# A change to a kernel

A Trainium2 kernel in Tile for eight cores. Each change is traced through the code before it is run; then its result is given, and at the end why.

## The inputs

From the reference program:

~~~python
kernel_name = 'mk_sandwich_d1_jaxref_r8_d90a60'
_drawn_inputs = setup_float32
def setup_float32(seed: int=0):
    np.random.seed(seed)
    _w = jnp.asarray
    def _L0_attn_setup():
        import jax, jax.numpy as jnp
        import numpy as np
        B, S, D = (2, 256, 128)
        H, P = (16, 64)
        NUM_OUT = 128
        key = jax.random.key(0)
        ks = jax.random.split(key, 9)
        sc = 0.05
        return {'x': jax.random.normal(ks[0], (B, S, D), jnp.float32), 'q_w': jax.random.normal(ks[1], (H, P, D), jnp.float32) * sc, 'q_b': jax.random.normal(ks[2], (H, 1, P), jnp.float32) * sc, 'k_w': jax.random.normal(ks[3], (H, P, D), jnp.float32) * sc, 'k_b': jax.random.normal(ks[4], (H, 1, P), jnp.float32) * sc, 'v_w': jax.random.normal(ks[5], (H, P, D), jnp.float32) * sc, 'v_b': jax.random.normal(ks[6], (H, 1, P), jnp.float32) * sc, 'l_w': jax.random.normal(ks[7], (NUM_OUT, P * H), jnp.float32) * sc, 'l_b': jax.random.normal(ks[8], (1, NUM_OUT), jnp.float32) * sc}
    _L0_attn_in = _L0_attn_setup()
    def _L0_ffn_setup():
        import jax, jax.numpy as jnp
        import numpy as np
        B, S, D, FF, E, L = (8, 256, 128, 512, 16, 4)
        def _unipool_layer(xt, router, W1, W2):
            logits = xt @ router
            probs = jax.nn.softmax(logits, axis=-1)
            w = jnp.max(probs, axis=-1)
            idx = jnp.argmax(probs, axis=-1)
            def body(acc, params):
                w1, w2, i = params
                h = jax.nn.silu(xt @ w1) @ w2
                sel = jnp.where(idx == i, w, 0.0)
                return (acc + sel[:, None] * h, None)
            out, _ = jax.lax.scan(body, jnp.zeros_like(xt), (W1, W2, jnp.arange(W1.shape[0])))
            return out
        key = jax.random.key(0)
        k0, k1, k2, k3 = jax.random.split(key, 4)
        x = jax.random.normal(k0, (B, S, D), dtype=jnp.float32)
        routers = jax.random.normal(k1, (L, D, E), dtype=jnp.float32) * 0.02
        W1 = jax.random.normal(k2, (E, D, FF), dtype=jnp.float32) * 0.02
        W2 = jax.random.normal(k3, (E, FF, D), dtype=jnp.float32) * 0.02
        return {'x': x, 'routers': routers, 'W1': W1, 'W2': W2}
    _L0_ffn_in = _L0_ffn_setup()
    _d = {'L0_attn_x': _L0_attn_in['x'], 'L0_attn_q_w': _L0_attn_in['q_w'], 'L0_attn_q_b': _L0_attn_in['q_b'], 'L0_attn_k_w': _L0_attn_in['k_w'], 'L0_attn_k_b': _L0_attn_in['k_b'], 'L0_attn_v_w': _L0_attn_in['v_w'], 'L0_attn_v_b': _L0_attn_in['v_b'], 'L0_attn_l_w': _L0_attn_in['l_w'], 'L0_attn_l_b': _L0_attn_in['l_b'], 'L0_ffn_routers': _L0_ffn_in['routers'], 'L0_ffn_W1': _L0_ffn_in['W1'], 'L0_ffn_W2': _L0_ffn_in['W2']}
    _x0 = _d['L0_attn_x']
    _d['L0_attn_x'] = jax.random.normal(jax.random.fold_in(jax.random.key(0), 1), (4, 512, 128), dtype=_x0.dtype)
    del _x0
    return _d
def setup_float32(seed=0):
    import zlib
    import numpy as np
    out = dict(_drawn_inputs(seed))
    spreads = {}
    factors = {'L0_attn_q_b': 8.0,
     'L0_attn_k_b': 3.369,
     'L0_ffn_routers': 8.0,
     'L0_ffn_W1': 8.0,
     'L0_ffn_W2': 8.0}
    for name, (base, spread) in spreads.items():
        noise = np.random.default_rng([zlib.crc32(name.encode()), seed]).standard_normal(out[name].shape)
        drawn = base * np.exp(spread * noise) if base else spread * noise
        out[name] = jnp.asarray(drawn.astype(out[name].dtype))
    for name, factor in factors.items():
        out[name] = (out[name] * factor).astype(out[name].dtype)
    return out
def setup_inputs():
    return {k: jnp.asarray(v).astype(jnp.bfloat16) for k, v in setup_float32(0).items()}
~~~

## The kernel

This version passes the check below. Parts that the changes do not touch are left out, as marked.

~~~python
from concourse import bass, mybir
from concourse.libnrt import (
    PhysicalAddress,
    get_dma_mask_from_physical,
    logical_to_physical_core_id,
)
from concourse.kernels.custom_comms.operand import DstId, remote_transfer
from concourse.masks import make_identity
F32 = mybir.dt.float32
F32R = mybir.dt.float32r
BF = mybir.dt.bfloat16
F16 = mybir.dt.float16
I32 = mybir.dt.int32
A = mybir.ActivationFunctionType
ALU = mybir.AluOpType
X = mybir.AxisListType.X
PSUM = bass.MemoryType.PSUM
def input_shard_spec():
    return {
        "L0_attn_x": (("core_a", "core_b"), None, None),
        "L0_attn_q_w": ("hbm", None, None),
        "L0_attn_k_w": ("hbm", None, None),
        "L0_attn_v_w": ("hbm", None, None),
        "L0_attn_q_b": ("hbm", None, None),
        "L0_attn_k_b": ("hbm", None, None),
        "L0_attn_v_b": ("hbm", None, None),
# ... lines 27 to 33 stand in the diff
    for i in range(n):
        nc.vector.bn_stats(out=st[:, i, :], in_=x[:, i, :])
    for i in range(n):
# ... lines 37 to 45 stand in the diff
    ps = arm.pa.phys
    free = get_dma_mask_from_physical(ps, pd) & ~taken
    mine = [e for e in range(16) if free >> e & 1][:n_engines]
    assert len(mine) == n_engines
    pa = PhysicalAddress.from_phys(pd)
    return [DstId(rid=pa.rid, pnc=pa.pnc)], sum(1 << e for e in mine)
def kernel(tc, ins, outs):
    nc = tc.nc
    x_in = ins["L0_attn_x"]
    out = outs[0]
    with tc.sbuf_pool(name="per", bufs=1) as per, tc.manual_schedule():
        xb = per.tile([128, 4, 128], BF, name="xb")
        nc.sync.dma_start(out=xb[:].rearrange("p (h j) d -> p h j d", h=2),
                          in_=x_in[:, :, :].rearrange("b (h p j) d -> p (b h) j d", h=2, p=128))
        wq = per.tile([128, 4, 128], BF, name="wq")
        wk = per.tile([128, 4, 128], BF, name="wk")
# ... lines 62 to 75 stand in the diff
        for i in range(4):
            e = slice(4 * i, 4 * i + 4)
            nc.sync.dma_start(out=W[:, e, 0:512], in_=ins["L0_ffn_W1"][e, :, :].rearrange("e d f -> d e f"))
            for c in range(4):
                nc.sync.dma_start(out=W[:, e, 512 + c * 128 : 640 + c * 128], in_=ins["L0_ffn_W2"][e, c * 128 : c * 128 + 128, :].rearrange("e p d -> p e d"))
        mhalf = per.tile([128, 4], F32, name="mhalf")
        nc.vector.memset(mhalf[:], -0.5)
        idf = per.tile([128, 128], F32, name="idf")
# ... lines 84 to 110 stand in the diff
            xh = at.tile([128, 512], BF, name="xh")
# ... lines 112 to 154 stand in the diff
                qh, ql, kh, kl = qks[p]
                kc = slice(kt * 128, kt * 128 + 128)
                ss = ps_s(), ps_s()
                for i, (kk, qq) in enumerate(((kh, qh), (kl, qh), (kh, ql))):
                    for s, lo in zip(ss, (0, 64)):
                        nc.tensor.matmul(s[:], kk[lo : lo + 64, kc], qq[lo : lo + 64, :], start=(i == 0), stop=(i == 2))
                nm = at.tile([128, 2], F32, name="nm", tag="nm", bufs=4)
                z = at.tile([128, 2], F32, name="z", tag="z", bufs=4)
                es = [at.tile([128, 512], F32R, name="e", tag="e", bufs=8) for _ in ss]
                for i, s in enumerate(ss):
                    nc.vector.tensor_reduce(out=nm[:, i : i + 1], in_=s[:], op=ALU.max, axis=X, negate=True)
                    nc.scalar.activation(out=es[i][:], in_=s[:], func=A.Exp, bias=nm[:, i : i + 1], accum_out=z[:, i : i + 1])
                st[g] = (z, es)
            def vscale(g):
                p, kt = divmod(g, 4)
# ... lines 170 to 227 stand in the diff
            for arm in tc.SwitchCoreId([mybir.EngineType.Pool], n=512):
                rank = arm.logical % 8
                h = rank & 1
# ... lines 231 to 238 stand in the diff
                    taken |= mask
                    tr.append(remote_transfer(dst_ids=ids, dma_engine_mask=mask, remote_sem=cc.sems[0].sem, src=src, dst=dst))
# ... lines 241 to 261 stand in the diff
            cc.remote_dma_broadcast_einops(every[:], yb[:].rearrange("p j d -> p (j d)"), remote_sem=cc.sems[0], repeat="R p f -> S p R f")
            cc.wait_inc(cc.sems[0], 16, acquire=[every[:]])
        ov = out[:, :, :].rearrange("b (h p j) d -> p (b h) (j d)", h=2, p=128)
        nc.sync.dma_start(out=ov[:, 0:4, :], in_=every[:, 0:4, :])
        nc.scalar.dma_start(out=ov[:, 4:8, :], in_=every[:, 4:8, :])
def moe_consts(tc, nc, per, idf):
    c = {}
    ones = per.tile([128, 128], BF, name="c_ones")
    nc.gpsimd.memset(ones[:], 1.0)
    su = per.tile([128, 128], BF, name="c_su")
    nc.gpsimd.memset(su[:], 1.0)
    nc.gpsimd.affine_select(out=su[:], in_=su[:], pattern=[[1, 128]], base=0, channel_multiplier=-1,
                            compare_op=ALU.is_gt, fill=0.0)
    m4 = per.tile([128, 128], BF, name="c_m4")
    nc.gpsimd.tensor_scalar(out=m4[:], in0=idf[:], scalar1=-4096.0, scalar2=None, op0=ALU.mult)
    idh = per.tile([128, 128], F16, name="c_idh")
    nc.gpsimd.tensor_copy(idh[:], idf[:])
    onesh = per.tile([128, 128], F16, name="c_onesh")
    nc.gpsimd.memset(onesh[:], 1.0)
    ti = per.tile([128, 512], I32, name="c_ti")
    ce = per.tile([1, 16], BF, name="c_ce")
    nc.gpsimd.iota(ti[0:1, 0:16], pattern=[[256, 16]], base=2048, channel_multiplier=0)
    nc.gpsimd.tensor_copy(ce[:], ti[0:1, 0:16])
    desc = per.tile([128, 16], F32, name="c_desc")
    nc.gpsimd.iota(ti[:, 0:16], pattern=[[-1, 16]], base=16, channel_multiplier=0)
    nc.gpsimd.tensor_copy(desc[:], ti[:, 0:16])
    krow = per.tile([128, 512], F16, name="c_krow")
    nc.gpsimd.iota(ti[:].rearrange("p (e i) -> p e i", i=C), pattern=[[256, 16], [1, C]], base=-2048, channel_multiplier=0)
    nc.gpsimd.tensor_copy(krow[:], ti[:])
    pi = per.tile([128, 2], I32, name="c_pi")
    nc.gpsimd.iota(pi[:, 0:1], pattern=[[0, 1]], base=0, channel_multiplier=1)
    nc.vector.tensor_scalar(out=pi[:, 1:2], in0=pi[:, 0:1], scalar1=31, scalar2=None, op0=ALU.bitwise_and)
    pf = per.tile([128, 3], F32, name="c_pf")
    nc.vector.tensor_copy(pf[:, 0:2], pi[:])
    nc.vector.tensor_tensor(out=pf[:, 2:3], in0=pf[:, 0:1], in1=pf[:, 1:2], op=ALU.subtract)
    kcol = per.tile([128, 4], F32, name="c_kcol")
    for g in range(4):
        nc.vector.scalar_tensor_tensor(out=kcol[:, g : g + 1], in0=pf[:, 2:3], scalar=8.0, in1=pf[:, 1:2], op0=ALU.mult, op1=ALU.add)
        nc.vector.tensor_scalar(out=kcol[:, g : g + 1], in0=kcol[:, g : g + 1], scalar1=1024.0 * g - 2048.0, scalar2=None, op0=ALU.add)
    o32 = per.tile([128, 128], BF, name="c_o32")
    nc.gpsimd.memset(o32[:], 1.0 / 32)
    cb = per.tile([1, 16], BF, name="c_cb")
    nc.gpsimd.memset(cb[:], -33.0 / 64)
    srow = per.tile([128, 8, 16], F32, name="c_srow")
    kaddr = per.tile([128, 8], F32, name="c_kaddr")
    irow = per.tile([128, 32], F32, name="c_irow")
    nc.gpsimd.iota(ti[:, 0:128].rearrange("p (s e) -> p s e", e=16), pattern=[[1, 8], [0, 16]], base=0, channel_multiplier=0)
    nc.gpsimd.tensor_copy(srow[:], ti[:, 0:128].rearrange("p (s e) -> p s e", e=16))
    nc.gpsimd.iota(ti[:, 0:8], pattern=[[32, 8]], base=32 - 2048, channel_multiplier=0)
    nc.gpsimd.tensor_copy(kaddr[:], ti[:, 0:8])
    nc.gpsimd.iota(ti[:, 0:32], pattern=[[1, 32]], base=0, channel_multiplier=0)
    nc.gpsimd.tensor_copy(irow[:], ti[:, 0:32])
    magic = per.tile([128, 16], F32, name="c_magic")
    nc.vector.memset(magic[:], 12582912.0)
    c.update(ones=ones, su=su, m4=m4, idh=idh, onesh=onesh, ce=ce, desc=desc, krow=krow, kcol=kcol, magic=magic, o32=o32, cb=cb, srow=srow, kaddr=kaddr, irow=irow)
    return c
def moe(tc, nc, xt, W, wr, idf, cst, xout, nlayers=4):
    with tc.sbuf_pool(name="moe", bufs=1) as mp, tc.tile_pool(name="mps", bufs=1, space=PSUM) as pp:
        def sb(shape, dt, name, bufs=2):
            return mp.tile(shape, dt, name=name, tag=name, bufs=bufs)
        def pz(shape=(128, 512)):
            return pp.tile(list(shape), F32, name="pz", tag="pz", bufs=3)
        def mm(out, lhsT, rhs, start, stop, **kw):
            nc.tensor.matmul(out, lhsT, rhs, start=start, stop=stop, skip_group_check=True, **kw)
        px = pp.tile([128, 256], F32, name="pXT", tag="pXT")
        for t in range(2):
            nc.tensor.transpose(px[:, t * 128 : t * 128 + 128], xt[:, t, :], idf[:])
        xTh = sb([128, 256], BF, "xTh")
        xTl = sb([128, 256], F16, "xTl")
        nc.scalar.copy(xTh[:], px[:, 0:256])
        nc.vector.tensor_tensor(out=xTl[:], in0=px[:, 0:256], in1=xTh[:], op=ALU.subtract)
        xkh = sb([128, 2, 128], BF, "xkh")
        xkl = sb([128, 2, 128], F16, "xkl")
        nc.scalar.copy(xkh[:], xt[:])
        nc.vector.tensor_tensor(out=xkl[:], in0=xt[:], in1=xkh[:], op=ALU.subtract)
        wprev = None
        pending = None
        for l in range(nlayers):
            pr = pp.tile([128, 512], F32, name="pR", tag="pR")
            pkb = pr[:, 256:512]
            pl = pr[:, 0:32].rearrange("p (t e) -> p t e", t=2)
            pk = pr[:, 32:64].rearrange("p (t e) -> p t e", t=2)
            pc = pr[:, 64:80]
            pkc = pr[:, 80:82]
            for t in range(2):
                c = slice(t * 128, t * 128 + 128)
# ... lines 348 to 352 left out
            for t in range(2):
                nc.vector.scalar_tensor_tensor(out=ew[:, t, :], in0=pl[:, t, :], scalar=mx[:, t : t + 1], in1=cst["desc"][:], op0=ALU.is_equal, op1=ALU.mult)
# ... lines 355 to 357 left out
            nc.vector.tensor_tensor(out=raw[:], in0=cst["desc"][:].unsqueeze(1).to_broadcast([128, 2, 16]),
                                    in1=m2[:].unsqueeze(2).to_broadcast([128, 2, 16]), op=ALU.is_equal)
            d = sb([128, 2, 16], F32, "d")
            nc.vector.tensor_tensor(out=d[:], in0=pl, in1=mx[:].unsqueeze(2).to_broadcast([128, 2, 16]), op=ALU.subtract)
            if pending is not None:
                pending()
            for t in range(2):
                mm(pk[:, t, :], cst["ones"][0:1, :], cst["ce"][:], t == 0, False)
            for t in range(2):
                mm(pk[:, t, :], cst["m4"][:], raw[:, t, :], False, False)
                if t:
                    mm(pk[:, t, :], cst["ones"][:], raw[:, 0, :], False, False)
                mm(pk[:, t, :], cst["su"][:], raw[:, t, :], False, True)
            mm(pc, cst["ones"][0:1, :], cst["cb"][:], True, False)
            for t in range(2):
                mm(pc, cst["o32"][:], raw[:, t, :], False, t == 1)
            key = sb([128, 2], F32, "key")
            nc.vector.tensor_reduce(out=key[:], in_=pk, op=ALU.min, axis=X)
            P = sb([128, 2, 768], BF, "P")
            for t in range(2):
                nc.vector.tensor_scalar(out=P[:, t, 0:512], in0=cst["krow"][:], scalar1=key[:, t : t + 1], scalar2=None, op0=ALU.is_equal)
            gh = pz()
            gl = pz()
            for (gg, src) in ((gh, xkh), (gl, xkl)):
                for t in range(2):
                    mm(gg[:], src[:, t, :], P[:, t, 0:512], t == 0, t == 1)
            xgh = sb([128, 768], BF, "xgh")
            xgl = sb([128, 768], F16, "xgl")
            nc.scalar.copy(xgh[:, 0:512], gh[:])
            nc.scalar.copy(xgl[:, 0:512], gl[:])
            cm = sb([128, 16], F32, "cm")
            nc.vector.tensor_scalar(out=cm[:], in0=pc, scalar1=-31.0 / 64, scalar2=12582912.0, op0=ALU.max, op1=ALU.add)
            ov = sb([128, 16], F32, "ov")
            nc.vector.tensor_tensor_scan(out=ov[:], data0=cm[:], data1=cst["magic"][:], initial=0.0, op0=ALU.add, op1=ALU.subtract)
            ovb = ov[:].unsqueeze(1).to_broadcast([128, 8, 16])
            le = sb([128, 8, 16], F32, "le")
            nc.vector.tensor_tensor(out=le[:], in0=ovb, in1=cst["srow"][:], op=ALU.is_le)
            es = sb([128, 8], F32, "es")
            nc.vector.tensor_reduce(out=es[:], in_=le[:], op=ALU.add, axis=X)
            off = sb([1, 8], I32, "off")
            nc.vector.tensor_scalar(out=off[:], in0=es[0:1, :], scalar1=15.0, scalar2=512.0, op0=ALU.min, op1=ALU.mult)
            dgk = sb([128, 2, 128], F16, "dgk")
            for t in range(2):
                nc.vector.tensor_scalar(out=dgk[:, t, :], in0=cst["idh"][:], scalar1=key[:, t : t + 1], scalar2=None, op0=ALU.mult)
            nc.vector.tensor_tensor(out=le[:], in0=ovb, in1=le[:], op=ALU.mult)
# ... lines 403 to 405 left out
            nc.vector.scalar_tensor_tensor(out=kc[:], in0=ox[:], scalar=-32.0, in1=cst["kaddr"][:], op0=ALU.mult, op1=ALU.add)
            nc.vector.scalar_tensor_tensor(out=kc[:], in0=es[:], scalar=256.0, in1=kc[:], op0=ALU.mult, op1=ALU.add)
            kro = sb([128, 8, 32], F16, "kro")
            nc.vector.tensor_tensor(out=kro[:], in0=kc[:].unsqueeze(2).to_broadcast([128, 8, 32]),
                                    in1=cst["irow"][:].unsqueeze(1).to_broadcast([128, 8, 32]), op=ALU.add)
# ... lines 411 to 413 left out
            _, offs = nc.values_load_multi_w_load_instructions(
                off[0:1, :], engines=[mybir.EngineType.Pool], min_val=0, max_val=15 * 512,
                skip_runtime_bounds_check_because="clamped to [0, 15*512] by the min above; a count of experts is not negative")
# ... lines 417 to 422 left out
            if wprev is not None:
                nc.gpsimd.tensor_tensor(out=d[:], in0=d[:], in1=wprev[:].unsqueeze(2).to_broadcast([128, 2, 16]), op=ALU.mult)
            def gate_a():
                nc.scalar.activation(out=th[:], in_=d[:], func=A.Tanh, scale=0.5)
                nc.gpsimd.tensor_scalar(out=dn[:], in0=th[:], scalar1=-1.0, scalar2=1.0, op0=ALU.mult, op1=ALU.add)
            def gate_b():
                nc.vector.reciprocal(dn[:], dn[:])
                nc.vector.scalar_tensor_tensor(out=dn[:], in0=th[:], scalar=1.0, in1=dn[:], op0=ALU.add, op1=ALU.mult)
                nc.vector.tensor_reduce(out=w[:], in_=dn[:], op=ALU.add, axis=X)
                nc.vector.reciprocal(w[:], w[:])
            S = sb([128, 6, 256], BF, "S")
            kb = sb([128, 256], F16, "kb")
            kcc = sb([128, 2], F32, "kcc")
            def sel_row():
                mm(pkb, cst["onesh"][:], dgk[:].rearrange("p g c -> p (g c)"), True, True)
                nc.scalar.copy(kb[:], pkb)
            def sel_col():
                for g in range(2):
                    mm(pkc[:, g : g + 1], kro[0:1, 4 * g : 4 * g + 4, :].rearrange("p s i -> p (s i)"), cst["onesh"][0:1, 0:1], True, True)
                nc.scalar.copy(kcc[:], pkc)
            def selector(g):
                kcl = cst["kcol"][:, g : g + 1] if g < 4 else kcc[:, g - 4 : g - 3]
                nc.vector.tensor_scalar(out=S[:, g, :], in0=kb[:], scalar1=kcl, scalar2=None, op0=ALU.is_equal)
# ... lines 446 to 448 left out
            def w1(g):
                z = pz()
                for s in range(4):
                    for c in range(4):
                        o = z[:, (s * 4 + c) * 32 : (s * 4 + c) * 32 + 32]
                        cols = slice(g * 128 + s * 32, g * 128 + s * 32 + 32)
                        lw = wts(g, s)[:, c * 128 : c * 128 + 128]
                        mm(o, lw, xgh[:, cols], s == 0 and c == 0, False)
                        mm(o, lw, xgl[:, cols], False, True)
                hf = sb([128, 512], F32, "hf", 3)
                hh = sb([128, 512], BF, "hh", 4)
                hl = sb([128, 512], F16, "hl", 4)
                nc.scalar.activation(out=hh[:], in_=z[:], func=A.Silu)
                nc.scalar.activation(out=hf[:], in_=z[:], func=A.Silu)
                nc.vector.tensor_tensor(out=hl[:], in0=hf[:], in1=hh[:], op=ALU.subtract)
                hs[g] = (hh, hl)
            yh = sb([128, 6, 128], BF, "yh")
            yl = sb([128, 6, 128], F16, "yl")
            def w2(g):
                y = pp.tile([128, 128], F32, name="y", tag="y", bufs=2)
# ... lines 469 to 473 left out
                nc.scalar.copy(yh[:, g, :], y[:])
                nc.vector.tensor_tensor(out=yl[:, g, :], in0=y[:], in1=yh[:, g, :], op=ALU.subtract)
            last = l == nlayers - 1
            pXT = pp.tile([128, 256], F32, name="pXT", tag="pXT")
            pXk = pp.tile([128, 256], F32, name="pXk", tag="pXk")
            def scatter(g):
# ... lines 480 to 482 left out
                for t in range(2):
                    c = slice(t * 128, t * 128 + 128)
# ... lines 485 to 487 left out
            def gather_ov():
                gv = pz()
                k = 0
                for (o, src) in ((0, xkh), (256, xkl)):
                    for t in range(2):
                        mm(gv[:, o : o + 256], src[:, t, :], P[:, t, 512:768], k == 0, t == 1)
                        k += 1
                nc.scalar.copy(xgh[:, 512:768], gv[:, 0:256])
# ... lines 496 to 525 left out
            if last:
                for t in range(2):
                    nc.vector.tensor_scalar(out=xout[:, t, :], in0=pXk[:, t * 128 : t * 128 + 128], scalar1=w[:, t : t + 1], scalar2=None, op0=ALU.mult)
            else:
                xTh = sb([128, 256], BF, "xTh")
                xTl = sb([128, 256], F16, "xTl")
                nc.scalar.copy(xTh[:], pXT[:])
                nc.vector.tensor_tensor(out=xTl[:], in0=pXT[:], in1=xTh[:], op=ALU.subtract)
                xkh = sb([128, 2, 128], BF, "xkh")
                xkl = sb([128, 2, 128], F16, "xkl")
                for t in range(2):
                    src = pXk[:, t * 128 : t * 128 + 128]
                    nc.scalar.activation(out=xkh[:, t, :], in_=src, func=A.Copy, scale=w[:, t : t + 1])
                def pending(pXk=pXk, xkl=xkl, xkh=xkh, w=w):
                    for t in range(2):
                        nc.vector.scalar_tensor_tensor(out=xkl[:, t, :], in0=pXk[:, t * 128 : t * 128 + 128], scalar=w[:, t : t + 1],
                                                       in1=xkh[:, t, :], op0=ALU.mult, op1=ALU.subtract)
                wprev = w
~~~

## The check

Each version is built for the chip and then run in the instruction-level simulator with its race detector on. The run must end, and the outputs must be finite and agree with the reference within bounds. A version can fail by a data race, a semaphore race, a deadlock, NaN or inf, wrong values, a read of memory that it has not written, or a refusal by the build. The simulator fills memory that was never written with NaN and refuses most reads of bytes that still belong to an earlier tile. Tile gives a tile its slot at its first write; tiles of one tag take their slots in the order in which the code first writes them, while other ready work may be reordered; a deadlock over slots is found when the kernel is built. The race detector takes semaphore waits and drains, with what follows from them, as order. Queue order serves between TensorE's matmuls and transposes, except in the row-tile case below; on another engine it does not order a compute instruction's write after an earlier compute instruction's read, whatever the distance. It also counts as data races, when nothing orders them, two engines on one PSUM bank and 32-partition quadrant, reads included; two matmuls from different row tiles of one tiling mode into one bank and quadrant; and two Pool instructions in which different Q7 cores both read or both write the same 16 partitions, the cores being counted from each operand's start partition. A wait on an engine's compute instruction covers its earlier compute instructions. Most reads of SBUF or PSUM bytes last written under another tensor's name are refused, padding included.

## Change 1, to the kernel above

~~~diff
--- before.py
+++ after.py
@@ -27,7 +27,7 @@
         "L0_attn_l_w": (None, "hbm"),
     }
 C = 32
-def layernorm(nc, pool, x, n, outs, mhalf, tag):
+def ln_stats(nc, pool, x, n, mhalf, tag, nmr=False):
     st = pool.tile([128, n, 6], F32, name=f"st{tag}")
     mv = pool.tile([128, n, 2], F32, name=f"mv{tag}")
     rs = pool.tile([128, n], F32, name=f"rs{tag}")
@@ -37,9 +37,14 @@
         nc.vector.bn_aggr(out=mv[:, i, :], in_=st[:, i, :])
     nc.vector.tensor_scalar(out=rs[:], in0=mv[:, :, 1], scalar1=1e-5, scalar2=None, op0=ALU.add)
     nc.gpsimd.tensor_tensor(out=rs[:], in0=rs[:], in1=mhalf[:, 0:n], op=ALU.pow)
-    for i in range(n):
-        nc.vector.tensor_scalar(out=outs(i), in0=x[:, i, :], scalar1=mv[:, i, 0:1], scalar2=rs[:, i : i + 1],
-                                op0=ALU.subtract, op1=ALU.mult)
+    nm = None
+    if nmr:
+        nm = pool.tile([128, n], F32, name=f"nm{tag}")
+        nc.vector.scalar_tensor_tensor(out=nm[:], in0=mv[:, :, 0], scalar=-1.0, in1=rs[:], op0=ALU.mult, op1=ALU.mult)
+    return mv, rs, nm
+def ln_apply(nc, out, x, mv, rs, i):
+    nc.vector.tensor_scalar(out=out, in0=x[:, i, :], scalar1=mv[:, i, 0:1], scalar2=rs[:, i : i + 1],
+                            op0=ALU.subtract, op1=ALU.mult)
 def transfers_to(arm, dst_rank, n_engines, taken):
     base = arm.logical - arm.logical % 8
     pd = logical_to_physical_core_id(base + dst_rank, arm.node_id_4 & 1, trn_type="TRN2")
@@ -62,14 +67,13 @@
         wv = per.tile([128, 4, 128], BF, name="wv")
         for eng, w, n in ((nc.scalar, wq, "q"), (nc.scalar, wk, "k"), (nc.sync, wv, "v")):
             eng.dma_start(out=w[:], in_=ins[f"L0_attn_{n}_w"][:, :, :].rearrange("h p d -> (h p) d").rearrange("(t p) d -> p t d", p=128))
-        kb4 = per.tile([4, 128], BF, name="kb4")
-        nc.gpsimd.dma_start(out=kb4[:], in_=ins["L0_attn_k_b"][:, :, :].rearrange("(t h) o p -> t (h o p)", h=2))
-        vb = per.tile([128, 512], BF, name="vb")
-        nc.gpsimd.dma_start(out=vb[:], in_=ins["L0_attn_v_b"][:, :, :].rearrange("h o p -> o (h p)").to_broadcast([128, 512]))
-        lb = per.tile([128, 128], BF, name="lb")
-        nc.gpsimd.dma_start(out=lb[:], in_=ins["L0_attn_l_b"][:, :].to_broadcast([128, 128]))
+        b8 = per.tile([8, 128], BF, name="b8")
+        nc.scalar.dma_start(out=b8[0:4, :], in_=ins["L0_attn_k_b"][:, :, :].rearrange("(t h) o p -> t (h o p)", h=2))
+        nc.scalar.dma_start(out=b8[4:8, :], in_=ins["L0_attn_v_b"][:, :, :].rearrange("(t h) o p -> t (h o p)", h=2))
         lw = per.tile([128, 512], BF, name="lw")
         nc.sync.dma_start(out=lw[:], in_=ins["L0_attn_l_w"][:, :])
+        lb = per.tile([128, 1], BF, name="lb")
+        nc.sync.dma_start(out=lb[:], in_=ins["L0_attn_l_b"][:, :].rearrange("o d -> d o"))
         wr = per.tile([128, 4, 16], BF, name="wr")
         nc.sync.dma_start(out=wr[:], in_=ins["L0_ffn_routers"][:, :, :].rearrange("l d e -> d l e"))
         W = per.tile([128, 16, 1024], BF, name="W")
@@ -84,27 +88,47 @@
         make_identity(nc, idf[:])
         idb = per.tile([128, 128], BF, name="idb")
         nc.vector.tensor_copy(idb[:], idf[:])
-        po = per.tile([128, 4, 128], F32, name="po")
+        cst = moe_consts(tc, nc, per, idf)
+        po = per.tile([128, 512], F32, name="po")
         with tc.sbuf_pool(name="att", bufs=1) as at, \
                 tc.tile_pool(name="ps", bufs=1, space=PSUM) as pp:
-            def ps_s(dt=F32):
+            def ps_s():
                 return pp.tile([128, 512], F32, name="s", tag="s", bufs=4)
-            def ps_c():
-                return pp.tile([128, 512], F32, name="c", tag="c", bufs=2)
-            pso = pp.tile([128, 4, 128], F32, name="pso", tag="o")
-            xn = at.tile([128, 4, 128], F32, name="xn")
-            layernorm(nc, at, xb[:], 4, lambda i: xn[:, i, :], mhalf, "a")
+            def ps_m(dt=F32):
+                return pp.tile([128, 512], dt, name="m", tag="m", bufs=3)
+            pso = pp.tile([128, 512], F32, name="pso", tag="o")
             wT = {}
-            for n, w in (("q", wq), ("k", wk), ("v", wv)):
-                pt = pp.tile([128, 512], BF, name="pt", tag="m")
+            for n, w in (("q", wq), ("k", wk)):
+                pt = ps_m(BF)
                 for t in range(4):
                     nc.tensor.transpose(pt[:, t * 128 : (t + 1) * 128], w[:, t, :], idb[:])
                 wT[n] = at.tile([128, 512], BF, name=f"wT{n}")
                 nc.scalar.copy(wT[n][:], pt[:])
-            ptk = pp.tile([128, 4], BF, name="ptk", tag="m")
-            nc.tensor.transpose(ptk[:], kb4[:], idb[0:4, 0:4])
-            kb = at.tile([128, 4], F32, name="kb")
-            nc.scalar.copy(kb[:], ptk[:])
+            ptb = pp.tile([128, 8], BF, name="ptb", tag="m", bufs=3)
+            nc.tensor.transpose(ptb[:], b8[:], idb[0:8, 0:8])
+            bT = at.tile([128, 8], F32, name="bT")
+            nc.scalar.copy(bT[:], ptb[:])
+            pt = pp.tile([128, 512], BF, name="lwp", tag="s", bufs=4)
+            for t in range(4):
+                nc.tensor.transpose(pt[:, t * 128 : (t + 1) * 128], lw[:, t * 128 : (t + 1) * 128], idb[:])
+            lwT = at.tile([128, 4, 128], BF, name="lwT")
+            nc.scalar.copy(lwT[:].rearrange("p t o -> p (t o)"), pt[:])
+            xn = at.tile([128, 4, 128], F32, name="xn")
+            mv, rs, nmr = ln_stats(nc, at, xb[:], 4, mhalf, "a", nmr=True)
+            for i in range(4):
+                if i % 2:
+                    nc.scalar.activation(out=xn[:, i, :], in_=xb[:, i, :], func=A.Identity, scale=rs[:, i : i + 1], bias=nmr[:, i : i + 1])
+                else:
+                    ln_apply(nc, xn[:, i, :], xb[:], mv, rs, i)
+            mh = at.tile([128, 1024], BF, name="mh")
+            ml = at.tile([128, 1024], F16, name="ml")
+            pms = [ps_m(), ps_m()]
+            for h in range(8):
+                lo = (h % 2) * 64
+                nc.tensor.matmul(pms[h // 4][:, (h % 4) * 128 : (h % 4) * 128 + 128], wv[lo : lo + 64, h // 2, :], lwT[lo : lo + 64, h // 2, :],
+                                 start=True, stop=True, skip_group_check=True)
+            bvr = at.tile([128, 4, 128], BF, name="bvr")
+            nc.vector.tensor_copy(bvr[:], bT[:, 4:8].unsqueeze(2).to_broadcast([128, 4, 128]))
             px = ps_s()
             for t in range(4):
                 nc.tensor.transpose(px[:, t * 128 : (t + 1) * 128], xn[:, t, :], idf[:])
@@ -112,43 +136,43 @@
             xl = at.tile([128, 512], F16, name="xl")
             nc.scalar.copy(xh[:], px[:])
             nc.vector.tensor_tensor(out=xl[:], in0=px[:], in1=xh[:], op=ALU.subtract)
-            def proj_a(p):
-                pq = pp.tile([128, 512], F32, name="pq", tag="m")
+            def proj(n, p):
+                pq = ps_m()
                 c = slice(p * 128, p * 128 + 128)
-                nc.tensor.matmul(pq[:], wT["q"][:, c], xh[:], start=True, stop=False)
-                nc.tensor.matmul(pq[:], wT["q"][:, c], xl[:], start=False, stop=True)
-                qh = at.tile([128, 512], BF, name="qh", tag="qh", bufs=2)
-                ql = at.tile([128, 512], F16, name="ql", tag="ql", bufs=2)
-                nc.scalar.activation(out=qh[:], in_=pq[:], func=A.Copy, scale=0.125)
-                nc.vector.scalar_tensor_tensor(out=ql[:], in0=pq[:], scalar=0.125, in1=qh[:], op0=ALU.mult, op1=ALU.subtract)
-                return qh, ql
-            def proj_b(p):
-                c = slice(p * 128, p * 128 + 128)
-                pk = pp.tile([128, 512], F32, name="pk", tag="m")
-                nc.tensor.matmul(pk[:], wT["k"][:, c], xh[:], start=True, stop=False)
-                nc.tensor.matmul(pk[:], wT["k"][:, c], xl[:], start=False, stop=True)
-                kh = at.tile([128, 512], BF, name="kh", tag="kh", bufs=2)
-                kl = at.tile([128, 512], F16, name="kl", tag="kl", bufs=2)
-                nc.scalar.activation(out=kh[:], in_=pk[:], func=A.Identity, bias=kb[:, p : p + 1])
-                nc.vector.scalar_tensor_tensor(out=kl[:], in0=pk[:], scalar=kb[:, p : p + 1], in1=kh[:], op0=ALU.add, op1=ALU.subtract)
-                return kh, kl
-            qks = {0: proj_a(0) + proj_b(0)}
-            v = at.tile([128, 4, 512], F32, name="v")
-            for t in range(4):
-                pv = ps_c() if t % 2 else ps_s()
-                c = slice(t * 128, t * 128 + 128)
-                nc.tensor.matmul(pv[:], xh[:, c], wT["v"][:], start=True, stop=False)
-                nc.tensor.matmul(pv[:], xl[:, c], wT["v"][:], start=False, stop=True)
-                nc.vector.tensor_tensor(out=v[:, t, :], in0=pv[:], in1=vb[:], op=ALU.add)
-            lw2 = at.tile([128, 8, 2, 64], BF, name="lw2")
-            for r in range(2):
-                nc.gpsimd.tensor_copy(lw2[:, :, r, :], lw[:].rearrange("p (h c) -> p h c", h=8))
-            lwT = at.tile([128, 8, 128], BF, name="lwT")
-            for g in range(2):
-                pt = pp.tile([128, 4, 128], BF, name="pt", tag="m")
-                for i in range(4):
-                    nc.tensor.transpose(pt[:, i, :], lw2[:, g * 4 + i, :, :].rearrange("p r c -> p (r c)"), idb[:])
-                nc.scalar.copy(lwT[:, g * 4 : g * 4 + 4, :], pt[:])
+                nc.tensor.matmul(pq[:], wT[n][:, c], xh[:], start=True, stop=False)
+                nc.tensor.matmul(pq[:], wT[n][:, c], xl[:], start=False, stop=True)
+                hi = at.tile([128, 512], BF, name=n + "h", tag=n + "h", bufs=2)
+                lo = at.tile([128, 512], F16, name=n + "l", tag=n + "l", bufs=2)
+                if n == "q":
+                    nc.scalar.activation(out=hi[:], in_=pq[:], func=A.Copy, scale=0.125)
+                    nc.vector.scalar_tensor_tensor(out=lo[:], in0=pq[:], scalar=0.125, in1=hi[:], op0=ALU.mult, op1=ALU.subtract)
+                else:
+                    nc.scalar.activation(out=hi[:], in_=pq[:], func=A.Identity, bias=bT[:, p : p + 1])
+                    nc.vector.scalar_tensor_tensor(out=lo[:], in0=pq[:], scalar=bT[:, p : p + 1], in1=hi[:], op0=ALU.add, op1=ALU.subtract)
+                return hi, lo
+            qks = {0: proj("q", 0) + proj("k", 0)}
+            for j in range(2):
+                c = slice(j * 512, j * 512 + 512)
+                nc.scalar.copy(mh[:, c], pms[j][:])
+                nc.vector.tensor_tensor(out=ml[:, c], in0=pms[j][:], in1=mh[:, c], op=ALU.subtract)
+            bias = at.tile([128, 8, 128], F32, name="bias")
+            def vbias(j):
+                pb = ps_m()
+                for h in range(4 * j, 4 * j + 4):
+                    lo = (h % 2) * 64
+                    nc.tensor.matmul(pb[:, (h % 4) * 128 : (h % 4) * 128 + 128], bvr[lo : lo + 64, h // 2, :], lwT[lo : lo + 64, h // 2, :],
+                                     start=True, stop=True, skip_group_check=True)
+                nc.scalar.copy(bias[:, 4 * j : 4 * j + 4, :].rearrange("p h o -> p (h o)"), pb[:])
+            v = at.tile([128, 4, 8, 128], F32, name="v")
+            def values(kt, j):
+                pv = ps_m()
+                c = slice(j * 512, j * 512 + 512)
+                k = slice(kt * 128, kt * 128 + 128)
+                nc.tensor.matmul(pv[:], xh[:, k], mh[:, c], start=True, stop=False)
+                nc.tensor.matmul(pv[:], xl[:, k], mh[:, c], start=False, stop=False)
+                nc.tensor.matmul(pv[:], xh[:, k], ml[:, c], start=False, stop=True)
+                nc.vector.tensor_tensor(out=v[:, kt, 4 * j : 4 * j + 4, :].rearrange("p h o -> p (h o)"), in0=pv[:],
+                                        in1=bias[:, 4 * j : 4 * j + 4, :].rearrange("p h o -> p (h o)"), op=ALU.add)
             st = {}
             def scores(g):
                 p, kt = divmod(g, 4)
@@ -170,58 +194,36 @@
                 z, es = st[g]
                 rz = at.tile([128, 2], F32, name="rz", tag="rz", bufs=4)
                 nc.vector.reciprocal(rz[:], z[:])
-                vf = at.tile([128, 2, 64], F32, name="vf", tag="vf", bufs=3)
-                vs = at.tile([128, 2, 2, 64], F32R, name="vs", tag="vs", bufs=3)
-                nc.gpsimd.tensor_tensor(out=vf[:], in0=v[:, kt, p * 128 : p * 128 + 128].rearrange("p (a b) -> p a b", a=2),
-                                        in1=rz[:].unsqueeze(2).to_broadcast([128, 2, 64]), op=ALU.mult)
-                nc.gpsimd.tensor_copy(vs[:, :, 0, :], vf[:])
-                nc.gpsimd.tensor_tensor(out=vs[:, :, 1, :], in0=vf[:], in1=vs[:, :, 0, :].bitcast(F32), op=ALU.subtract)
+                vs = at.tile([128, 2, 128], F32R, name="vs", tag="vs", bufs=4)
+                nc.gpsimd.tensor_tensor(out=vs[:], in0=v[:, kt, 2 * p : 2 * p + 2, :],
+                                        in1=rz[:].unsqueeze(2).to_broadcast([128, 2, 128]), op=ALU.mult)
                 st[g] = (vs, es)
-            cs = {}
-            def ctx(g):
-                p, kt = divmod(g, 4)
+            def attend(g):
                 vs, es = st.pop(g)
-                if kt == 0:
-                    cs[p] = (ps_c(), ps_c())
                 for i in range(2):
-                    nc.tensor.matmul(cs[p][i][:], vs[:, i, :, :].rearrange("p r c -> p (r c)"), es[i][:], start=(kt == 0), stop=(kt == 3))
-            ch, cl = {}, {}
-            def ctx_hi(p):
-                for i in range(2):
-                    ch[2 * p + i] = at.tile([128, 512], BF, name="ch", tag="ch", bufs=4)
-                    nc.scalar.copy(ch[2 * p + i][:], cs[p][i][:])
-            def ctx_lo(p):
-                for i in range(2):
-                    cl[2 * p + i] = at.tile([128, 512], F16, name="cl", tag="cl", bufs=4)
-                    nc.vector.tensor_tensor(out=cl[2 * p + i][:], in0=cs[p][i][:], in1=ch[2 * p + i][:], op=ALU.subtract)
-            def oproj(h):
-                for src in (ch[h], cl[h]):
-                    for t in range(4):
-                        nc.tensor.matmul(pso[:, t, :], src[:, t * 128 : t * 128 + 128], lwT[:, h, :],
-                                         start=(h == 0 and t == 0 and src is ch[h]), stop=(h == 7 and src is cl[h]),
-                                         skip_group_check=True)
-            for g in range(19):
+                    nc.tensor.matmul(pso[:], vs[:, i, :], es[i][:], start=(g == 0 and i == 0), stop=(g == 15 and i == 1))
+            nxt = {}
+            for g in range(18):
                 p, kt = divmod(g, 4)
                 if g < 16:
                     scores(g)
+                if g == 0:
+                    vbias(0)
+                if g == 4:
+                    vbias(1)
+                if g < 8:
+                    values(g % 4, g // 4)
                 if 1 <= g < 17:
                     vscale(g - 1)
-                if g >= 6 and (g - 6) % 4 < 2:
-                    oproj(2 * ((g - 6) // 4) + (g - 6) % 4)
-                if 2 <= g < 18:
-                    ctx(g - 2)
-                    if (g - 2) % 4 == 3:
-                        ctx_hi((g - 2) // 4)
-                        ctx_lo((g - 2) // 4)
-                if p < 3 and kt == 2:
-                    qa = proj_a(p + 1)
-                if p < 3 and kt == 3:
-                    qks[p + 1] = qa + proj_b(p + 1)
-            oproj(7)
-            nc.scalar.copy(po[:, 0:2, :], pso[:, 0:2, :])
-            nc.vector.tensor_copy(po[:, 2:4, :], pso[:, 2:4, :])
-        ra = per.tile([128, 2, 128], F32, name="ra")
-        rb = per.tile([128, 2, 128], F32, name="rb")
+                if 2 <= g:
+                    attend(g - 2)
+                if p < 3 and kt == 0:
+                    nxt["q"] = proj("q", p + 1)
+                if p < 3 and kt == 1:
+                    qks[p + 1] = nxt["q"] + proj("k", p + 1)
+            nc.scalar.copy(po[:], pso[:])
+        ra = per.tile([128, 256], F32, name="ra")
+        rb = per.tile([128, 256], F32, name="rb")
         xr = per.tile([128, 2, 128], BF, name="xr")
         with tc.collective(replica_groups=[list(range(8))], shared_outs=[ra[:], rb[:], xr[:]], sems=2) as cc:
             passed = cc.remote_sem_update_broadcast(cc.sems[1]).ins
@@ -231,8 +233,8 @@
                 taken = 0
                 tr = []
                 for (dst_rank, n, src, dst) in (
-                    (rank ^ 1, 8, po[:, 2 * (1 - h) : 2 * (1 - h) + 2, :], ra[:]),
-                    (rank, 5, po[:, 2 * h : 2 * h + 2, :], rb[:]),
+                    (rank ^ 1, 8, po[:, 256 * (1 - h) : 256 * (1 - h) + 256], ra[:]),
+                    (rank, 5, po[:, 256 * h : 256 * h + 256], rb[:]),
                     (rank, 3, xb[:, 2 * h : 2 * h + 2, :], xr[:]),
                 ):
                     ids, mask = transfers_to(arm, dst_rank, n, taken)
@@ -241,21 +243,29 @@
                 cc.remote_dma_fused(tr)
             cc.wait_inc(cc.sems[0], 16, acquire=[ra[:], rb[:]])
             cc.wait_inc(cc.sems[1], passed.remote_sem_inc(), acquire=[xr[:]])
-        att = per.tile([128, 2, 128], F32, name="att_o")
-        nc.vector.tensor_tensor(out=att[:], in0=ra[:], in1=rb[:], op=ALU.add)
-        nc.vector.tensor_tensor(out=att[:], in0=att[:], in1=lb[:].unsqueeze(1).to_broadcast([128, 2, 128]), op=ALU.add)
         x1 = per.tile([128, 2, 128], F32, name="x1")
-        layernorm(nc, per, att[:], 2, lambda i: x1[:, i, :], mhalf, "b")
-        nc.vector.tensor_tensor(out=x1[:], in0=x1[:], in1=xr[:], op=ALU.add)
-        xt = per.tile([128, 2, 128], F32, name="xt0", tag="xt", bufs=2)
-        layernorm(nc, per, x1[:], 2, lambda i: xt[:, i, :], mhalf, "c")
-        cst = moe_consts(tc, nc, per, idf)
+        xt = per.tile([128, 2, 128], F32, name="xt0")
+        with tc.tile_pool(name="px", bufs=1, space=PSUM) as pp:
+            oT = per.tile([128, 256], F32, name="oT")
+            nc.vector.scalar_tensor_tensor(out=oT[:], in0=ra[:], scalar=lb[:], in1=rb[:], op0=ALU.add, op1=ALU.add)
+            att = pp.tile([128, 2, 128], F32, name="att")
+            for t in range(2):
+                nc.tensor.transpose(att[:, t, :], oT[:, t * 128 : t * 128 + 128], idf[:])
+            mv, rs, _ = ln_stats(nc, per, att[:], 2, mhalf, "b")
+            for i in range(2):
+                ln_apply(nc, x1[:, i, :], att[:], mv, rs, i)
+            nc.vector.tensor_tensor(out=x1[:], in0=x1[:], in1=xr[:], op=ALU.add)
+            mv, rs, _ = ln_stats(nc, per, x1[:], 2, mhalf, "c")
+            for i in range(2):
+                ln_apply(nc, xt[:, i, :], x1[:], mv, rs, i)
         xo = per.tile([128, 2, 128], F32, name="xo")
         moe(tc, nc, xt, W, wr, idf, cst, xo)
         xt = xo
         y = per.tile([128, 2, 128], F32, name="y")
         yb = per.tile([128, 2, 128], BF, name="yb")
-        layernorm(nc, per, xt[:], 2, lambda i: y[:, i, :], mhalf, "d")
+        mv, rs, _ = ln_stats(nc, per, xt[:], 2, mhalf, "d")
+        for i in range(2):
+            ln_apply(nc, y[:, i, :], xt[:], mv, rs, i)
         nc.vector.tensor_tensor(out=yb[:], in0=x1[:], in1=y[:], op=ALU.add)
         every = per.tile([128, 8, 256], BF, name="every")
         with tc.collective(replica_groups=[list(range(8))], shared_outs=[every[:]], sems=1) as cc:
~~~

### Trace

1. The hunks in order.
 - `layernorm` splits into `ln_stats` (`st`, `mv`, `rs`, optional `nm`) and `ln_apply`.
 - Loads: `kb4`, `vb` and the wide `lb` go; `b8` [8,128] and a [128,1] `lb` come.
 - Setup: `moe_consts` moves up; `po` becomes [128,512]; PSUM tags are now `s` (4), `m` (3), `o` (1); `lwT` becomes [128,4,128]; new `ptb`, `bT`, `lwp`, `mh`, `ml`, `pms`, `bvr`.
 - Projections: one `proj`, then `vbias`, `values`, with `v` [128,4,8,128] now holding values already folded with the output weight.
 - Main loop: `vscale`, `attend`, 18 trips, a single accumulator `pso`; `ctx` and `oproj` go.
 - Exchange: flat 256-column slices of `po`; `ra`, `rb` are [128,256].
 - After it: `oT`, transposes into `att` in PSUM, `ln_stats` for "b", "c", "d".

2. Layernorm. `nm` is -mean times rs, written by VectorE after `rs`; the odd tiles use `scale=rs`, `bias=nmr` on ScalarE, giving x*rs - mean*rs, equal to `ln_apply`. GpSimd touches only `rs` and `mhalf`, both SBUF. In "b" the input `att` is PSUM, read by `bn_stats` and `tensor_scalar` on VectorE with one PSUM tensor each and SBUF pointer scalars. Legal.

3. Biases. `b8[0:4]` holds k_b and `b8[4:8]` v_b, together all 8 rows, written before the transpose with `idb[0:8, 0:8]`. `bT[:, 0:4]` is indexed by `p` in 0..3, and `bT[:, 4:8]` feeds `bvr`. Row (h%2)*64+c of column h//2 is head h, element c. `lb` is one bf16 per partition, and after the layout swap the partition of `ra` is the output channel, so the pointer scalar is the right axis. The Trainium skill's VectorE page lets a [P,1] scalar be read at its own dtype. No fault.

4. PSUM space: 4 + 3 + 1 = 8 banks in the attention pool. `lwp` shares tag `s` at 1 KiB, `ptb` shares `m`. `px` closes before `moe` opens. The budget fits.

5. Slots of tag `m`. First writes run q `pt`, k `pt`, `ptb`, `pms[0]`, `pms[1]`, proj q, proj k. Does proj k block on `pms`, whose readers come later? `pms` keeps two slots until the `mh`/`ml` copies. Proj q takes the third, freed by `ql`'s subtract, which needs only `qh`. A slot taken from the free pool then serves proj k, and `kh`, `kl` precede the `pms` copies. With free-pool allocation there is no cycle. A strict rotation would put proj k on the slot of `pms[0]` and would cycle, but allocation is described as from a free pool.

6. Mathematics of the fold. For head h, `pms` holds, by `wv[lo:lo+64, h // 2, :]` against `lwT[lo:lo+64, h // 2, :]`, the sum over c of wv[c,d]*lw[o,c], a [128 d,128 o] block. `values` multiplies the tokens by it in hi/lo parts and adds the bias block; `attend` sums vs[k,o]*es[k,q] over 16 groups and two heads. `start` holds at g=0,i=0 only and `stop` at g=15,i=1. The old route applied the weight afterwards; by linearity the sums agree.

7. Loop order. Trip g=0: `scores(0)`, `vbias(0)`, `values(0,0)`. Trip 1: `values(1,0)`, `vscale(0)` reads kt=0 heads 0,1. Trip 8: `vscale(7)` reads kt=3, heads 2,3, from j=0 written at g=3. Trip 9: `vscale(8)` reads kt=0 heads 4,5, written at g=4. Trip 17: `attend(15)`. `qks[1]` is made at g=1 and first used at g=4. `qh` and `kh` have two buffers, the older pair being last used at g=3. `es` has 8 buffers against two per trip, freed after two trips. Every read follows its write.

8. Now the row tiles of the two 64-row matmul loops. The lines are
`lo = (h % 2) * 64`
`nc.tensor.matmul(pms[h // 4][:, (h % 4) * 128 : (h % 4) * 128 + 128], wv[lo : lo + 64, h // 2, :], lwT[lo : lo + 64, h // 2, :], ...)`.
By hand: h=0 has operands at partitions 0-63, output `pms[0]` columns 0-127. h=1 has operands at 64-127, output `pms[0]` columns 128-255. h=2 returns to 0-63, columns 256-383; h=3 is 64-127, columns 384-511. h=4..7 repeat in `pms[1]`. Each output covers 128 partitions, hence all four quadrants of one 2 KiB bank.

9. Question: does anything order h=0 before h=1? No instruction on another engine stands between them, so no semaphore wait separates them. The Trainium skill's tensor-engine page puts the row tile at where `lhsT`/`rhs` start, so these are row tiles 0 and 64 of one 64-row mode, which may run concurrently. Its PSUM page says different row tiles may not access one bank at the same time and that software must keep them apart; Tile gives two TensorE instructions queue order only. The check states that queue order does not serve across row tiles.

10. Could the existing code show the same pattern as harmless? `scores` uses `zip(ss, (0, 64))`, where the two row tiles have separate `s` tiles, hence separate banks. In `moe`, `cst["ones"][0:1, :]` is followed by full 128-row matmuls, a different tiling mode; the `pkc` pair both sit on row tile 0. So the new loop is the first printed place where two row tiles of one mode share a bank.

11. `vbias` repeats it: `pb` takes h=0..3 from `bvr[lo : lo + 64, ...]` with lo alternating 0, 64, 0, 64, all in one bank. `start=True` on each is harmless by itself, since no block accumulates and clearing bits leaves data. The collision remains.

12. Remaining places. `vs` in F32R is written whole by one GpSimd multiply and read by TensorE; operands are SBUF. `oT` reads `ra` and `rb` under `acquire`. `po` is written whole by one ScalarE copy before the transfer. `att` transposes are F32 with `idf`, K=128. `moe_consts` depends on `idf`, which is made just above it. These close.

13. Weighing: the fold, slots and biases hold under the stated allocation; a slot deadlock at build is the lesser possibility. The unordered row tiles in `pms`, then in `pb`, arise on every schedule. The forecast is a data race reported in `pms[0]` between h=0 and h=1.

Verdict before the run: it fails with a data race (chance of passing: 6 in 100).

### Result

The version failed with a data race.

~~~text
concourse.bass_interp.WorkerRaceCondition: Worker process crashed during simulation: 1 (exit code 1), 2 (exit code 1), 3 (exit code 1), 4 (exit code 1), 5 (exit code 1), 6 (exit code 1), 7 (exit code 1), 8 (exit code 1)
Worker 1 raised bass_rust.PsumBankConflict: PSUM bank conflict (core 0): PE WRITE(m_252) and the earlier PE WRITE(m_252) both use PSUM bank 1, partitions 0-31, and nothing orders them: the earlier instruction is PE instruction #28 and engine PE is only synchronized with PE instructions through #26. PSUM collision: two Tensor Engine matmuls from different row tiles (stationary operands at SBUF partitions 0 and 64, tiling mode 64x128) write the same PSUM bank quadrant (partitions 0-127 and 0-127) without ordering. The PE array runs different row tiles of one tiling mode concurrently; on trn2 thi [cut]
Prior Instruction I-254 :  PE Matmult wait:S[Activation_88]>=4 out=[dt.float32@m_252_set:[[512, 128], [1, 128]]] in=[dt.bfloat16@lwT_228_set:[[512, 64], [1, 128]], dt.bfloat16@wv_103_set:[[512, 64], [1, 128]]] start_tensor_calc=True stop_tensor_calc=True tile_size=(64, 128) tile_position=(0, 0) ldweights=False  layer=timed_kernel
Current Instruction I-255 :  PE Matmult out=[dt.float32@m_252_set+128:[[512, 128], [1, 128]]] in=[dt.bfloat16@lwT_228_set+32768:[[512, 64], [1, 128]], dt.bfloat16@wv_103_set+32768:[[512, 64], [1, 128]]] start_tensor_calc=True stop_tensor_calc=True tile_size=(64, 128) tile_position=(64, 0) ldweights=False  layer=timed_kernel
Prior Instruction Traceback:
File "kernel.py", line 128, in kernel
nc.tensor.matmul(pms[h // 4][:, (h % 4) * 128 : (h % 4) * 128 + 128], wv[lo : lo + 64, h // 2, :], lwT[lo : lo + 64, h // 2, :],
~~~

## Trying a fix

Steps 8, 9 and 11 found this. I-254 is h=0 at tile_position (0, 0), I-255 is h=1 at (64, 0); both write `m_252`, the tile `pms[0]`, in bank 1, and PE is synchronized only through #26. `pb` repeats it, so each bank needs heads of one parity.

~~~diff
--- before.py
+++ after.py
@@ -126,5 +126,5 @@
             for h in range(8):
                 lo = (h % 2) * 64
-                nc.tensor.matmul(pms[h // 4][:, (h % 4) * 128 : (h % 4) * 128 + 128], wv[lo : lo + 64, h // 2, :], lwT[lo : lo + 64, h // 2, :],
+                nc.tensor.matmul(pms[h % 2][:, (h // 2) * 128 : (h // 2) * 128 + 128], wv[lo : lo + 64, h // 2, :], lwT[lo : lo + 64, h // 2, :],
                                  start=True, stop=True, skip_group_check=True)
             bvr = at.tile([128, 4, 128], BF, name="bvr")
@@ -153,15 +153,17 @@
             qks = {0: proj("q", 0) + proj("k", 0)}
             for j in range(2):
-                c = slice(j * 512, j * 512 + 512)
-                nc.scalar.copy(mh[:, c], pms[j][:])
-                nc.vector.tensor_tensor(out=ml[:, c], in0=pms[j][:], in1=mh[:, c], op=ALU.subtract)
+                pm = pms[j][:].rearrange("p (c o) -> p c o", o=128)
+                mhj = mh[:].rearrange("p (c r o) -> p r c o", r=2, o=128)[:, j, :, :]
+                mlj = ml[:].rearrange("p (c r o) -> p r c o", r=2, o=128)[:, j, :, :]
+                nc.scalar.copy(mhj, pm)
+                nc.vector.tensor_tensor(out=mlj, in0=pm, in1=mhj, op=ALU.subtract)
             bias = at.tile([128, 8, 128], F32, name="bias")
             def vbias(j):
                 pb = ps_m()
-                for h in range(4 * j, 4 * j + 4):
-                    lo = (h % 2) * 64
-                    nc.tensor.matmul(pb[:, (h % 4) * 128 : (h % 4) * 128 + 128], bvr[lo : lo + 64, h // 2, :], lwT[lo : lo + 64, h // 2, :],
+                lo = j * 64
+                for c in range(4):
+                    nc.tensor.matmul(pb[:, c * 128 : c * 128 + 128], bvr[lo : lo + 64, c, :], lwT[lo : lo + 64, c, :],
                                      start=True, stop=True, skip_group_check=True)
-                nc.scalar.copy(bias[:, 4 * j : 4 * j + 4, :].rearrange("p h o -> p (h o)"), pb[:])
+                nc.scalar.copy(bias[:].rearrange("p (c r) o -> p r c o", r=2)[:, j, :, :], pb[:].rearrange("p (c o) -> p c o", o=128))
             v = at.tile([128, 4, 8, 128], F32, name="v")
             def values(kt, j):
@@ -210,5 +212,4 @@
                 if g == 0:
                     vbias(0)
-                if g == 4:
                     vbias(1)
                 if g < 8:
~~~

Each `pms` tile and each `pb` now sees one row tile; a slot's next user waits for the readers. The strided copies put head 2c+r back at its place, and both parities of `bias` exist before `values(0, 0)`. Tag `m` still needs at most three slots at once. What remains is a hidden fault: `vs` is now rounded to F32R without its residual, which may move the router's choice, so wrong values are the main risk. Chance of passing: 71 in 100.

The patched version passed the check.

The run confirms that the patched version builds and gives values within bounds, so the feared loss from `vs` without its residual did not show; it was not run on a chip. The patch cures the fault: each `pms` tile and each `pb` tile is written from one row tile only. The try says that each bank needs heads of one parity, which is stricter than the rule: a semaphore wait between the two row tiles would also keep them apart. It gives up the placing of `vbias(1)` at g=4, now at g=0. The hunks for `pms` and for `pb` were not tested apart. No other printed place needs mending.

## Why change 1 failed

The deciding rule is the one step 9 takes from the PSUM page: different row tiles of one tiling mode may not access one bank and quadrant at the same time, and software must keep them apart.

Before the change the head products with the output weight used all 128 rows, through the doubled `lw2`, and `vb` was added on VectorE. In the attention part only `scores` had two 64-row tiles, each with its own bank.

The fault is real on a chip: the same page reports error 1004 at 4 or more fp32 columns per matmul, and each write here has 128.

The trace in hindsight. The forecast was right. Steps 8 and 9 decided it: the alternating row tiles in `pms[0]` and the missing wait between h=0 and h=1. Step 11's second place, `pb` in `vbias`, was not reached in the failing run, because the simulation stopped first; the patched version mends it too.

The slot doubt of step 5 is settled for the failing version: a program was built and simulated, so no slot deadlock arose. Step 5 rested there on the allocation from a free pool, which the build does not contradict.

To carry over. When a change adds matmuls of one tiling mode whose operands lie on different row tiles, such as 64-row operands at start partitions 0 and 64, check that the row tiles write different PSUM banks or different quadrants, or that a wait orders them. Disjoint columns of one bank and queue order do not separate them.
